# Spacing of the indirect gathers and scatters on the GpSimd queue in an RG-LRU plus mixture-of-experts kernel

A Trainium2 kernel in raw Bass, reviewed for correctness before it was run.

## The reference

~~~python
import numpy as np
import jax
import jax.numpy as jnp
def _softmax(x, axis=-1):
    return jax.nn.softmax(x, axis=axis)
def _gelu(x):
    return jax.nn.gelu(x, approximate=True)
def _silu(x):
    return jax.nn.silu(x)
def _sigmoid(x):
    return jax.nn.sigmoid(x)
def _layernorm(x, axis=-1, eps=1e-05):
    m = jnp.mean(x, axis=axis, keepdims=True)
    v = jnp.var(x, axis=axis, keepdims=True)
    return (x - m) / jnp.sqrt(v + eps)
def _scatter_add(tgt, idx, src, axis=0):
    return tgt.at[idx].add(src)
def _segment_sum(src, seg, n):
    return jax.ops.segment_sum(src, seg, n)
kernel_name = 'mk_prb_d1_jaxref_r8_05ca56'
def setup_inputs(seed: int=0):
    np.random.seed(seed)
    _w = jnp.asarray
    def _L0_attn_setup():
        import jax, jax.numpy as jnp
        import numpy as np
        EPS = 1e-06
        def _causal_depthwise_conv(x, conv_w, conv_b):
            B, L, d = x.shape
            lhs = jnp.transpose(x, (0, 2, 1))
            out = jax.lax.conv_general_dilated(lhs, conv_w, window_strides=(1,), padding=[(3, 0)], feature_group_count=d, dimension_numbers=('NCH', 'OIH', 'NCH'))
            out = out + conv_b[None, :, None]
            return jnp.transpose(out, (0, 2, 1))
        key = jax.random.key(seed)
        ks = jax.random.split(key, 8)
        B, L, d = (4, 512, 128)
        x = jax.random.normal(ks[0], (B, L, d), dtype=jnp.float32)
        conv_w = jax.random.normal(ks[1], (d, 1, 4), dtype=jnp.float32) * 0.02
        conv_b = jnp.zeros((d,), dtype=jnp.float32)
        lim = 1.0 / np.sqrt(d)
        W_r = jax.random.uniform(ks[2], (d, d), jnp.float32, -lim, lim)
        b_r = jax.random.uniform(ks[3], (d,), jnp.float32, -lim, lim)
        W_i = jax.random.uniform(ks[4], (d, d), jnp.float32, -lim, lim)
        b_i = jax.random.uniform(ks[5], (d,), jnp.float32, -lim, lim)
        log_a = jnp.full((d,), 7.5, dtype=jnp.float32)
        W_out = jax.random.uniform(ks[6], (d, d), jnp.float32, -lim, lim)
        gamma = jnp.ones((d,), dtype=jnp.float32)
        return {'x': x, 'conv_w': conv_w, 'conv_b': conv_b, 'W_r': W_r, 'b_r': b_r, 'W_i': W_i, 'b_i': b_i, 'log_a': log_a, 'W_out': W_out, 'gamma': gamma}
    _L0_attn_in = _L0_attn_setup()
    def _L0_ffn_setup():
        import math
        import jax, jax.numpy as jnp
        import numpy as np
        B, S, D, F, E = (8, 256, 128, 512, 8)
        CAPACITY_FACTOR = 1.0
        key = jax.random.key(seed)
        k1, k2, k3, k4 = jax.random.split(key, 4)
        x = jax.random.normal(k1, (B, S, D), dtype=jnp.float32)
        Wr = jax.random.normal(k2, (D, E), dtype=jnp.float32) * (1.0 / math.sqrt(D))
        W1 = jax.random.normal(k3, (E, D, F), dtype=jnp.float32) * (1.0 / math.sqrt(D))
        W2 = jax.random.normal(k4, (E, F, D), dtype=jnp.float32) * (1.0 / math.sqrt(F))
        return {'x': x, 'Wr': Wr, 'W1': W1, 'W2': W2}
    _L0_ffn_in = _L0_ffn_setup()
    _d = {'L0_attn_x': _L0_attn_in['x'], 'L0_attn_conv_w': _L0_attn_in['conv_w'], 'L0_attn_conv_b': _L0_attn_in['conv_b'], 'L0_attn_W_r': _L0_attn_in['W_r'], 'L0_attn_b_r': _L0_attn_in['b_r'], 'L0_attn_W_i': _L0_attn_in['W_i'], 'L0_attn_b_i': _L0_attn_in['b_i'], 'L0_attn_log_a': _L0_attn_in['log_a'], 'L0_attn_W_out': _L0_attn_in['W_out'], 'L0_attn_gamma': _L0_attn_in['gamma'], 'L0_ffn_Wr': _L0_ffn_in['Wr'], 'L0_ffn_W1': _L0_ffn_in['W1'], 'L0_ffn_W2': _L0_ffn_in['W2']}
    _x0 = _d['L0_attn_x']
    _d['L0_attn_x'] = jax.random.normal(jax.random.fold_in(jax.random.key(seed), 1), (16, 256, 128), dtype=_x0.dtype)
    del _x0
    return _d
def reference(L0_attn_x, L0_attn_conv_w, L0_attn_conv_b, L0_attn_W_r, L0_attn_b_r, L0_attn_W_i, L0_attn_b_i, L0_attn_log_a, L0_attn_W_out, L0_attn_gamma, L0_ffn_Wr, L0_ffn_W1, L0_ffn_W2):
    def _L0_attn_ref(x, conv_w, conv_b, W_r, b_r, W_i, b_i, log_a, W_out, gamma):
        import jax, jax.numpy as jnp
        import numpy as np
        EPS = 1e-06
        def _causal_depthwise_conv(x, conv_w, conv_b):
            B, L, d = x.shape
            lhs = jnp.transpose(x, (0, 2, 1))
            out = jax.lax.conv_general_dilated(lhs, conv_w, window_strides=(1,), padding=[(3, 0)], feature_group_count=d, dimension_numbers=('NCH', 'OIH', 'NCH'))
            out = out + conv_b[None, :, None]
            return jnp.transpose(out, (0, 2, 1))
        B, L, d = x.shape
        x_conv = _causal_depthwise_conv(x, conv_w, conv_b)
        r_t = jax.nn.sigmoid(x_conv @ W_r.T + b_r)
        i_t = jax.nn.sigmoid(x_conv @ W_i.T + b_i)
        a_base = jax.nn.sigmoid(log_a)
        a_t = a_base[None, None, :] ** (8.0 * r_t)
        inp = i_t * x_conv
        scale = jnp.sqrt(jnp.clip(1.0 - a_t * a_t, 0.0))
        def step(h, ab):
            a, b = ab
            h = a * h + b
            return (h, h)
        xs = (jnp.moveaxis(a_t, 1, 0), jnp.moveaxis(scale * inp, 1, 0))
        h0 = jnp.zeros((B, d), dtype=x.dtype)
        _, hs = jax.lax.scan(step, h0, xs)
        out = jnp.moveaxis(hs, 0, 1)
        out = out @ W_out.T
        rms = jax.lax.rsqrt(jnp.mean(out * out, axis=-1, keepdims=True) + EPS)
        return out * rms * gamma
    def _L0_ffn_ref(x, Wr, W1, W2):
        import math
        import jax, jax.numpy as jnp
        import numpy as np
        B, S, D, F, E = (8, 256, 128, 512, 8)
        CAPACITY_FACTOR = 1.0
        b, s, d = x.shape
        t = b * s
        cap = max(math.ceil(t * CAPACITY_FACTOR / E), 1)
        xf = x.reshape(t, d)
        probs = jax.nn.softmax(xf.astype(jnp.float32) @ Wr, axis=-1)
        eidx = jnp.argmax(probs, axis=-1)
        p_tok = jnp.take_along_axis(probs, eidx[:, None], axis=1)[:, 0]
        onehot = jax.nn.one_hot(eidx, E, dtype=jnp.int32)
        rank_all = jnp.cumsum(onehot, axis=0) - onehot
        rank = jnp.take_along_axis(rank_all, eidx[:, None], axis=1)[:, 0]
        keep = rank < cap
        slot = jnp.where(keep, rank, cap)
        dispatch = jnp.zeros((E, cap + 1), dtype=jnp.int32).at[eidx, slot].set(jnp.arange(t, dtype=jnp.int32))
        valid = jnp.zeros((E, cap + 1), dtype=bool).at[eidx, slot].set(keep)
        dispatch = dispatch[:, :cap]
        valid = valid[:, :cap]
        xe = xf[dispatch]
        h = jnp.maximum(jnp.einsum('ecd,edf->ecf', xe, W1), 0.0)
        ye = jnp.einsum('ecf,efd->ecd', h, W2)
        pe = p_tok[dispatch]
        ye = ye * (pe * valid.astype(ye.dtype))[:, :, None]
        y = jnp.zeros((t, d), dtype=x.dtype).at[dispatch.reshape(-1)].add(ye.reshape(E * cap, d).astype(x.dtype))
        return y.reshape(b, s, d)
    x = L0_attn_x
    xn = _layernorm(x, axis=-1)
    x = x + _L0_attn_ref(xn, L0_attn_conv_w, L0_attn_conv_b, L0_attn_W_r, L0_attn_b_r, L0_attn_W_i, L0_attn_b_i, L0_attn_log_a, L0_attn_W_out, L0_attn_gamma) + _L0_ffn_ref(xn, L0_ffn_Wr, L0_ffn_W1, L0_ffn_W2)
    return x
_drawn_inputs = setup_inputs
def setup_inputs(seed=0):
    import zlib
    import numpy as np
    out = dict(_drawn_inputs(seed))
    spreads = {'L0_attn_conv_b': (0.0, 0.1), 'L0_attn_log_a': (7.5, 0.2), 'L0_attn_gamma': (1.0, 0.2)}
    factors = {'L0_attn_W_r': 6.597, 'L0_attn_b_r': 8.0, 'L0_attn_b_i': 2.676}
    for name, (base, spread) in spreads.items():
        noise = np.random.default_rng([zlib.crc32(name.encode()), seed]).standard_normal(out[name].shape)
        drawn = base * np.exp(spread * noise) if base else spread * noise
        out[name] = jnp.asarray(drawn.astype(out[name].dtype))
    for name, factor in factors.items():
        out[name] = (out[name] * factor).astype(out[name].dtype)
    return out
~~~

## The kernel before

This version passed the check below.

Parts that the change does not touch are left out, as marked.

~~~python
from contextlib import ExitStack
import concourse.bass as bass
from concourse import mybir
F32 = mybir.dt.float32
I32 = mybir.dt.int32
F16 = mybir.dt.float16
F32R = mybir.dt.float32r
ALU = mybir.AluOpType
ACT = mybir.ActivationFunctionType
AX_X = mybir.AxisListType.X
P = 128
B, L, D = 16, 256, 128
T = B * L
E, F = 8, 512
CAP = T // E
C = 4
TC = T // C
SC = TC // L
NH = 8
HT = T // NH
NT = T // P
KF = F // P
WW = F + KF * D
ST = CAP // P
NS = E * ST
TAPS = 4
LN_EPS = 1e-5
RMS_EPS = 1e-6
LOGA_FLOOR = -20.0
ROUND = 1.5 * 2.0 ** 30
WR_T, WI_T, WO_T = 0, D, 2 * D
ROUTER = 3 * D
CONV_W = ROUTER + E
CONV_B, BIAS_R, BIAS_I, LOG_A = (CONV_W + TAPS + i for i in range(4))
NPAR = LOG_A + 1
def rglru_moe_kernel(nc, x, params, gamma, weights, xn_rows, y_rows, out):
    x_rows = x.rearrange("b l d -> (b l) d")
    out_rows = out.rearrange("b l d -> (b l) d")
    def tile_rows(dram, t0, nt):
        return dram[t0 * P:(t0 + nt) * P, :].rearrange("(t p) d -> p t d", p=P)
    def own_rows(dram, t0, nt):
        return dram[0:T, :].rearrange("(p t) d -> p t d", t=NT)[:, t0:t0 + nt, :]
    def tiles(buf, t0, nt):
        return buf[:, t0 * D:(t0 + nt) * D].rearrange("p (t d) -> p t d", d=D)
    with ExitStack() as ctx:
        def sb(name, shape, dt=F32):
            return ctx.enter_context(nc.sbuf_tensor(name, shape, dt))
        def psum(name):
            return ctx.enter_context(nc.psum_tensor(name, [P, 512], F32))
        def sem(name):
            return ctx.enter_context(nc.semaphore(name))
        par = sb("par", [P, NPAR])
        gam = sb("gam", [P, D])
        w_raw = sb("w_raw", [P, E, WW])
        w_hi = sb("w_hi", [P, 2, F], F32R)
        w_lo = sb("w_lo", [P, 2, F], F32R)
        x_tok = sb("x_tok", [P, NT * D])
        xn_tok = sb("xn_tok", [P, NT * D])
        xnT = sb("xnT", [P, T])
        xc = sb("xc", [P, T])
        dec = sb("dec", [P, T])
        inp = sb("inp", [P, T])
        sca = sb("sca", [P, T])
        h_sb = sb("h_sb", [P, KF * CAP])
        xg_hi = sb("xg_hi", [P, CAP], F32R)
        xg_lo = sb("xg_lo", [P, CAP], F32R)
        ident = sb("ident", [P, P])
        diag = sb("diag", [P, TAPS, P])
        ones = sb("ones", [P, P], F16)
        later = sb("later", [P, P], F16)
        offset = sb("offset", [P, E * NT], F16)
        tok_id = sb("tok_id", [P, NT], F16)
        block_id = sb("block_id", [P, ST, NT], F16)
        slot_in = sb("slot_in", [P, ST])
        spare = sb("spare", [P, E, ST])
        emask = sb("emask", [P, NT, E])
        tmask = sb("tmask", [P, E, NT])
        eps = sb("eps", [P, 3])
        quarter = eps[:, 2:3]
        stats = sb("stats", [P, NT, 3])
        std = sb("std", [P, NT])
        rstd = sb("rstd", [P, NT])
        nmr = sb("nmr", [P, NT])
        half_b = sb("half_b", [P, 2])
        lna = sb("lna", [P, 8])
        top = sb("top", [P, NT])
        eq = sb("eq", [P, NT, E])
        nth = sb("nth", [P, NT, E])
        shifted = sb("shifted", [P, NT, E])
        onehot = sb("onehot", [P, E, NT], F16)
        run = sb("run", [P, E, NT], F16)
        picked = sb("picked", [P, E, NT])
        rank = sb("rank", [P, NT])
        hi16 = sb("hi16", [P, NT], F16)
        lo16 = sb("lo16", [P, NT], F16)
        in_block = sb("in_block", [P, ST, NT], F16)
        block_val = sb("block_val", [P, ST, NT], F16)
        hi_val = sb("hi_val", [P, E, ST, NT], F16)
        low_eq = sb("low_eq", [P, P, NT], F16)
        empty = sb("empty", [P, E, ST])
        dump = sb("dump", [P, E, ST])
        idx_in = sb("idx_in", [P, NS], I32)
        idx_out = sb("idx_out", [P, NS], I32)
        keep = sb("keep", [P, NT])
        prob = sb("prob", [P, NT])
        sq = sb("sq", [P, D])
        ssq = sb("ssq", [P, NT])
        rms = sb("rms", [P, NT])
        values = inp[:, T // 2:T].bitcast(F16).rearrange("p (v t) -> p v t", t=NT)
        zeros = sca[:, 0:TC]
        gathered = xn_tok
        hs = xnT
        attn = sca
        ybuf = dec
        bank = [psum(f"bank{i}") for i in range(8)]
        tp = [bank[0], bank[1]]
        conv_bank = [bank[2], bank[3]]
        gate = [bank[4], bank[5]]
        hbank = [bank[0], bank[1], bank[2]]
        xg_bank = bank[3]
        tb = bank[6]
        logits = bank[6][:, 0:NT * E]
        table = bank[6][:, 0:NS]
        before = bank[7][:, 0:E * NT]
        totals = bank[7][:, E * NT:E * NT + E]
        obank = [bank[4], bank[5], bank[7]]
        def tile_of(e, s):
            if e == E - 1 and s >= 1:
                return hbank[s - 1][:, 0:D]
            return tb[:, s * D:(s + 1) * D]
        UNITS = ((0, 4), (4, 4), (8, 8), (16, 8), (24, 8))
        NU = len(UNITS)
        x_in = [sem(f"x_in{u}") for u in range(NU)]
        par_in = sem("par_in")
        gam_in = sem("gam_in")
        w_in = [sem(f"w_in{e}") for e in range(E)]
        zeroed = sem("zeroed")
        zero_out = sem("zero_out")
        xn_out = sem("xn_out")
        eps_done = sem("eps_done")
        ident_done = sem("ident_done")
        fill = sem("fill")
        consts = sem("consts")
        masks = sem("masks")
        valued = sem("valued")
        diag_done = sem("diag_done")
        coef = sem("coef")
        lna_act = sem("lna_act")
        stat_done = sem("stat_done")
        std_done = sem("std_done")
        rstd_done = sem("rstd_done")
        nmr_done = sem("nmr_done")
        norm_dve = sem("norm_dve")
        norm_act = sem("norm_act")
        norm_pool = sem("norm_pool")
        tp_done = sem("tp_done")
        xnT_act = sem("xnT_act")
        xnT_dve = sem("xnT_dve")
        logits_done = sem("logits_done")
        route = sem("route")
        onehot_done = sem("onehot_done")
        run_done = sem("run_done")
        before_done = sem("before_done")
        shift_done = sem("shift_done")
        exp_done = sem("exp_done")
        hi_done = sem("hi_done")
        low_done = sem("low_done")
        table_done = sem("table_done")
        dump_done = sem("dump_done")
        idx_done = sem("idx_done")
        prob_done = sem("prob_done")
        conv_mm = sem("conv_mm")
        conv_act = sem("conv_act")
        conv_dve = sem("conv_dve")
        gate_mm = sem("gate_mm")
        gate_free = sem("gate_free")
        decay_done = sem("decay_done")
        square_done = sem("square_done")
        clip_done = sem("clip_done")
        scale_done = sem("scale_done")
        gated_done = sem("gated_done")
        input_done = sem("input_done")
        scan_done = sem("scan_done")
        o_mm = sem("o_mm")
        ssq_done = sem("ssq_done")
        rms_std = sem("rms_std")
        rms_done = sem("rms_done")
        attn_done = sem("attn_done")
        sum_done = sem("sum_done")
        gather_in = [sem(f"gather_in{e}") for e in range(E)]
        w_hi_done = sem("w_hi_done")
        w_lo_done = sem("w_lo_done")
        xg_tp = sem("xg_tp")
        xg_done = sem("xg_done")
        xg_lo_done = sem("xg_lo_done")
        h_mm = sem("h_mm")
        h_done = sem("h_done")
        y_mm = sem("y_mm")
        y_done = sem("y_done")
        scattered = sem("scattered")
        y_in = [sem(f"y_in{n}") for n in range(NH)]
        weighed = sem("weighed")
        final_done = sem("final_done")
        stored = sem("stored")
        block = ctx.enter_context(nc.Block())
        POOL_TILES = (2, 3, 6, 7, 10, 11, 14, 15, 18, 19, 23, 26, 27, 31)
        ACT_TILES = (0, 1, 4, 5, 8, 9, 13, 16, 17, 22, 25)
        DVE_TILES = (12, 20, 21, 24, 28, 29, 30)
        DVE_HALVES = (7,)
        PE_CONV = 3
        def normalised(eng, n):
            for done, mine in ((norm_dve, DVE_TILES), (norm_act, ACT_TILES), (norm_pool, POOL_TILES)):
                count = sum(t < 4 * (n + 1) for t in mine)
                if count:
                    eng.wait_ge(done, count)
        def transposed(eng, n):
            if n in DVE_HALVES:
                eng.wait_ge(xnT_dve, sum(m <= n for m in DVE_HALVES))
            else:
                eng.wait_ge(xnT_act, n + 1 - sum(m <= n for m in DVE_HALVES))
        def convolved(eng, n):
            if n < PE_CONV:
                eng.wait_ge(conv_act, n + 1)
            else:
                eng.wait_ge(conv_dve, TAPS * (1 + (n - PE_CONV + 1) // 2))
        PE_AFTER_TABLE = "gates0"
        PE_AT = {0: "gates1", 1: "gates3", 4: "project0", 5: "project2", 6: "project4", 7: "project6 project7"}
        PE_AFTER = {0: "gates2", 4: "project1", 5: "project3", 6: "project5"}
        ACT_AT = {0: "decay0 gates1", 1: "gates3", 2: "decay3", 3: "scale1", 7: "squares6 squares7"}
        ACT_AFTER = {0: "gates2 decay1", 1: "decay2", 2: "scale0", 3: "scale2 scale3", 4: "squares0 squares1",
                     5: "squares2 squares3", 6: "squares4 squares5"}
        DVE_AT = {0: "gated0 clip0", 1: "gated1", 2: "gated3 clip2"}
        DVE_LATE = {1: "clip1 gated2", 2: "clip3", 3: "recur0 recur1", 4: "recur2 recur3", 5: "rows0 rows1",
                    6: "rows2 rows3 rows4", 7: "rows5 rows6 rows7"}
        DVE_AFTER = {}
        def stages(plan, e, names):
            for word in plan.get(e, "").split():
                stage = word.rstrip("0123456789")
                names[stage](int(word[len(stage):]))
        @block.sync
        def _(sp):
            for u, (t0, nt) in enumerate(UNITS):
                sp.dma_start(tiles(x_tok, t0, nt), tile_rows(x_rows, t0, nt)).then_inc(x_in[u], 16)
            for e in range(2):
                sp.dma_start(w_raw[:, e, :], weights[:, e * WW:(e + 1) * WW]).then_inc(w_in[e], 16)
            for u, (t0, nt) in enumerate(UNITS):
                normalised(sp, (t0 + nt) // 4 - 1)
                sp.dma_start(own_rows(xn_rows, t0, nt), tiles(xn_tok, t0, nt)).then_inc(xn_out, 16)
            sp.wait_ge(zeroed, 1)
            for c in range(C):
                sp.dma_start(y_rows[c * TC:(c + 1) * TC, :].rearrange("(p j) d -> p (j d)", p=P),
                             zeros).then_inc(zero_out, 16)
            for e in range(2, E):
                sp.dma_start(w_raw[:, e, :], weights[:, e * WW:(e + 1) * WW]).then_inc(w_in[e], 16)
            sp.wait_ge(scattered, 16 * NS)
            for n in range(NH):
                sp.dma_start(tiles(ybuf, 4 * n, 4), own_rows(y_rows, 4 * n, 4)).then_inc(y_in[n], 16)
            for n in range(0, NH, 2):
                sp.wait_ge(final_done, n + 1)
                sp.dma_start(tile_rows(out_rows, 4 * n, 4), tiles(ybuf, 4 * n, 4)).then_inc(stored, 16)
            sp.wait_ge(stored, 16 * NH)
        @block.gpsimd
        def _(pool):
            g = nc.gpsimd
            exact = dict(allow_small_or_imprecise_dtypes=True)
            g.memset(eps[:, 0:1], LN_EPS).then_inc(eps_done, 1)
            g.memset(eps[:, 1:2], RMS_EPS).then_inc(eps_done, 1)
            g.memset(eps[:, 2:3], 0.25).then_inc(eps_done, 1)
            g.memset(ident[:, :], 0.0).then_inc(fill, 1)
            g.memset(ones[:, :], 1.0).then_inc(fill, 1)
            g.memset(later[:, :], 0.0).then_inc(fill, 1)
            pool.wait_ge(fill, 1)
            g.affine_select(out=ident[:, :], in_=ident[:, :], compare_op=ALU.not_equal, fill=1.0, base=0,
                            pattern=[[-1, P]], channel_multiplier=1).then_inc(ident_done, 1)
            pool.wait_ge(fill, 3)
            g.affine_select(out=later[:, :], in_=later[:, :], compare_op=ALU.is_ge, fill=-1.0, base=0,
                            pattern=[[1, P]], channel_multiplier=-1).then_inc(consts, 1)
            g.iota(tok_id[:, :], [[1, NT]], base=-T // 2, channel_multiplier=NT, **exact).then_inc(consts, 1)
            g.iota(block_id[:, :, :], [[P, ST], [0, NT]], base=0, channel_multiplier=0, **exact).then_inc(consts, 1)
            g.iota(slot_in[:, :], [[P, ST]], base=0, channel_multiplier=1, **exact).then_inc(consts, 1)
            g.iota(spare[:, :, :], [[CAP, E], [P, ST]], base=T // 2, channel_multiplier=1,
                   **exact).then_inc(consts, 1)
            def normalise(u):
                t0, nt = UNITS[u]
                pool.wait_ge(nmr_done, u + 1)
                for t in range(t0, t0 + nt):
                    if t in POOL_TILES:
                        g.tensor_scalar(xn_tok[:, t * D:(t + 1) * D], x_tok[:, t * D:(t + 1) * D], rstd[:, t:t + 1],
                                        nmr[:, t:t + 1], ALU.mult, ALU.add).then_inc(norm_pool, 1)
            def number(part):
                v0, v1 = part * P // 4, (part + 1) * P // 4
                g.iota(values[:, v0:v1, :], [[1, P // 4], [0, NT]], base=v0, channel_multiplier=0,
                       **exact).then_inc(valued, 1)
            number(0)
            normalise(0)
            number(1)
            normalise(1)
            pool.wait_ge(par_in, 16)
            pool.wait_ge(ident_done, 1)
            for k in range(TAPS):
                g.tensor_scalar(diag[:, k, :], ident[:, :], par[:, CONV_W + k:CONV_W + k + 1], 0.0, ALU.mult,
                                ALU.add).then_inc(diag_done, 1)
            normalise(2)
            normalise(3)
            normalise(4)
            number(2)
            number(3)
            def gather(e):
                for s in range(e * ST, (e + 1) * ST):
                    g.indirect_dma_start(gathered[:, s * D:(s + 1) * D], None, xn_rows,
                                         bass.IndirectOffsetOnAxis(ap=idx_in[:, s:s + 1], axis=0)
                                         ).then_inc(gather_in[e], 16)
            def scatter(e):
                for s in range(e * ST, (e + 1) * ST):
                    pool.wait_ge(y_done, s + 1 if e == E - 1 else ST * (e + 1))
                    g.indirect_dma_start(y_rows, bass.IndirectOffsetOnAxis(ap=idx_out[:, s:s + 1], axis=0),
                                         gathered[:, s * D:(s + 1) * D], None).then_inc(scattered, 16)
            pool.wait_ge(xn_out, 16 * NU)
            pool.wait_ge(tp_done, NH)
            pool.wait_ge(idx_done, 1)
            def pause():
                pool.nop(cycle_cnt=720)
            AHEAD = 4
            for e in range(AHEAD):
                gather(e)
                pause()
            pool.wait_ge(idx_done, 2)
            pool.wait_ge(zero_out, 16 * C)
            for e in range(E):
                scatter(e)
                pause()
                if e + AHEAD < E:
                    gather(e + AHEAD)
                    pause()
        @block.tensor
        def _(pe):
            mm = nc.tensor.matmul
            pe.wait_ge(ident_done, 1)
            for _ in range(24):
                mm(bank[7][:, 0:P], ident[:, :], ident[:, :], start=True, stop=True)
            def router(n):
                if n == 0:
                    pe.wait_ge(par_in, 16)
                transposed(pe, n)
                for t in range(4 * n, 4 * n + 4):
                    last = mm(logits[:, t * E:(t + 1) * E], xnT[:, t * P:(t + 1) * P],
                              par[:, ROUTER:ROUTER + E], start=True, stop=True)
                last.then_inc(logits_done, 1)
            for n in range(NH):
                normalised(pe, n)
                if n >= 2:
                    transposed(pe, n - 2)
                for i in range(4):
                    t = 4 * n + i
                    last = nc.tensor.transpose(tp[n % 2][:, i * P:(i + 1) * P],
                                               xn_tok[:, t * D:(t + 1) * D], ident[:, :])
                last.then_inc(tp_done, 1)
                if n >= 1:
                    router(n - 1)
            router(NH - 1)
            def conv(n, first, last_tap):
                if n == 0 and first == 0:
                    pe.wait_ge(diag_done, TAPS)
                elif n >= 2 and first == 0:
                    pe.wait_ge(conv_act, n - 1)
                cols = slice(n * HT, (n + 1) * HT)
                bnk = conv_bank[n % 2][:, :]
                src = xnT[:, cols].rearrange("d (s l) -> d s l", l=L)
                dst = bnk.rearrange("d (s l) -> d s l", l=L)
                for back in range(first, last_tap):
                    if back == 0:
                        ins = mm(bnk, diag[:, TAPS - 1, :], xnT[:, cols], start=True, stop=False)
                    else:
                        ins = mm(dst[:, :, back:], diag[:, TAPS - 1 - back, :], src[:, :, 0:L - back],
                                 start=False, stop=(back == TAPS - 1))
                if last_tap == TAPS:
                    ins.then_inc(conv_mm, 1)
            def gate_half(c, i):
                n = 4 * c + i
                convolved(pe, 2 * c + i % 2)
                if n >= 2:
                    pe.wait_ge(gate_free, n - 1)
                w = WR_T if i < 2 else WI_T
                mm(gate[n % 2][:, :], par[:, w:w + D], xc[:, c * TC + (i % 2) * HT:c * TC + (i % 2 + 1) * HT],
                   start=True, stop=True).then_inc(gate_mm, 1)
            def gates(c):
                for i in range(4):
                    gate_half(c, i)
            conv(0, 0, 2)
            pe.wait_ge(masks, 3)
            pe.wait_ge(consts, 5)
            mm(before, ones[:, :], offset[:, :], start=True, stop=False)
            pe.wait_ge(onehot_done, 1)
            mm(before, later[:, :], onehot[:, :, :].rearrange("p e t -> p (e t)"), start=False, stop=False)
            pe.wait_ge(run_done, 1)
            mm(before, ones[:, :], run[:, :, :].rearrange("p e t -> p (e t)"), start=False,
               stop=True).then_inc(before_done, 1)
            mm(totals, ones[:, :], run[:, :, NT - 1], start=True, stop=True).then_inc(before_done, 1)
            conv(0, 2, TAPS)
            conv(1, 0, 2)
            pe.wait_ge(shift_done, 1)
            pe.wait_ge(hi_done, 1)
            for t in range(NT):
                if t % (NT // 4) == 0:
                    pe.wait_ge(low_done, t // (NT // 4) + 1)
                last = mm(table, low_eq[:, :, t], hi_val[:, :, :, t].rearrange("p e s -> p (e s)"),
                          start=(t == 0), stop=(t == NT - 1))
            last.then_inc(table_done, 1)
            conv(1, 2, TAPS)
            conv(2, 0, TAPS)
            def turn(e):
                pe.wait_ge(gather_in[e], 16 * ST)
                if e == 0:
                    pe.wait_ge(conv_act, PE_CONV)
                else:
                    pe.wait_ge(xg_lo_done, e)
                for i in range(ST):
                    s = e * ST + i
                    last = nc.tensor.transpose(xg_bank[:, i * P:(i + 1) * P],
                                               gathered[:, s * D:(s + 1) * D], ident[:, :])
                last.then_inc(xg_tp, 1)
            def up(e):
                pe.wait_ge(xg_lo_done, e + 1)
                pe.wait_ge(w_lo_done, e + 1)
                for k in range(KF):
                    n = e * KF + k
                    if n >= 3:
                        pe.wait_ge(h_done, n - 2)
                    b = hbank[n % 3][:, :]
                    w = slice(k * P, (k + 1) * P)
                    mm(b, w_hi[:, e % 2, w], xg_hi[:, :], start=True, stop=False)
                    mm(b, w_hi[:, e % 2, w], xg_lo[:, :], start=False, stop=False)
                    mm(b, w_lo[:, e % 2, w], xg_hi[:, :], start=False, stop=True).then_inc(h_mm, 1)
            def down(e):
                if e == 0:
                    pe.wait_ge(idx_done, 2)
                else:
                    pe.wait_ge(y_done, ST * e)
                for s in range(ST):
                    for k in range(KF):
                        if s == 0:
                            pe.wait_ge(h_done, KF * e + k + 1)
                        last = mm(tile_of(e, s), h_sb[:, k * CAP + s * P:k * CAP + (s + 1) * P],
                                  w_raw[:, e, F + k * D:F + (k + 1) * D], start=(k == 0), stop=(k == KF - 1))
                    if s == ST - 1 or e == E - 1:
                        last.then_inc(y_mm, 1)
            def project(n):
                pe.wait_ge(scan_done, n // 2 + 1)
                if n >= 3:
                    pe.wait_ge(attn_done, 4 * (n - 2))
                else:
                    pe.wait_ge(gate_free, 4 * C)
                    pe.wait_ge(dump_done, 1)
                for i in range(4):
                    t = 4 * n + i
                    last = mm(obank[n % 3][:, i * D:(i + 1) * D], hs[:, t * P:(t + 1) * P],
                              par[:, WO_T:WO_T + D], start=True, stop=True)
                last.then_inc(o_mm, 1)
            names = {"gates": gates, "project": project}
            stages({0: PE_AFTER_TABLE}, 0, names)
            turn(0)
            up(0)
            for e in range(E):
                if e + 1 < E:
                    turn(e + 1)
                down(e)
                stages(PE_AT, e, names)
                if e + 1 < E:
                    up(e + 1)
                stages(PE_AFTER, e, names)
        @block.scalar
        def _(act):
            a = nc.scalar.activation
            act.dma_start(par[:, :], params).then_inc(par_in, 16)
            act.dma_start(gam[:, :], gamma.partition_broadcast(P)).then_inc(gam_in, 16)
            nc.scalar.preload_act_table_set("sqrt_and_others")
            def root(u):
                t0, nt = UNITS[u]
                if u == 0:
                    act.wait_ge(eps_done, 3)
                act.wait_ge(stat_done, (t0 + nt) // 2)
                a(std[:, t0:t0 + nt], stats[:, t0:t0 + nt, 2], ACT.Sqrt, bias=eps[:, 0:1],
                  scale=1.0 / D).then_inc(std_done, 1)
            def normalise(u):
                t0, nt = UNITS[u]
                act.wait_ge(nmr_done, u + 1)
                for t in range(t0, t0 + nt):
                    if t in ACT_TILES:
                        a(xn_tok[:, t * D:(t + 1) * D], x_tok[:, t * D:(t + 1) * D], ACT.Identity,
                          scale=rstd[:, t:t + 1], bias=nmr[:, t:t + 1]).then_inc(norm_act, 1)
            def untile(n):
                act.wait_ge(tp_done, n + 1)
                a(xnT[:, n * HT:(n + 1) * HT], tp[n % 2][:, :], ACT.Copy).then_inc(xnT_act, 1)
            root(0)
            root(1)
            normalise(0)
            normalise(1)
            untile(0)
            root(2)
            untile(1)
            normalise(2)
            root(3)
            untile(2)
            normalise(3)
            root(4)
            untile(3)
            normalise(4)
            untile(4)
            untile(5)
            untile(6)
            nc.scalar.preload_act_table_set("natural_log_exp_and_others")
            act.wait_ge(coef, 1)
            a(lna[:, 1:2], lna[:, 0:1], ACT.Exp, scale=-1.0).then_inc(lna_act, 1)
            act.wait_ge(shift_done, 1)
            a(shifted[:, :, :], shifted[:, :, :], ACT.Exp).then_inc(exp_done, 1)
            def biased(n):
                act.wait_ge(conv_mm, n + 1)
                a(xc[:, n * HT:(n + 1) * HT], conv_bank[n % 2][:, :], ACT.Identity,
                  bias=par[:, CONV_B:CONV_B + 1]).then_inc(conv_act, 1)
            def gates(c):
                if c == 0:
                    act.wait_ge(coef, 4)
# ... lines 523 to 825 left out
def kernel(**inputs):
# ... lines 827 to 843 left out
    args = [nc.dram_tensor(n, v.shape, mybir.dt.from_np(v.dtype), kind="ExternalInput").ap()
            for n, v in arrays.items()]
    xn_rows = nc.dram_tensor("xn_rows", (T, D), F32, kind="Internal").ap()
    y_rows = nc.dram_tensor("y_rows", (2 * T, D), F32, kind="Internal").ap()
    out = nc.dram_tensor("out_0", (B, L, D), F32, kind="ExternalOutput").ap()
# ... lines 849 to 852 left out
~~~

## The change

The GpSimd queue issues four-tile bursts of indirect gathers and scatters and leaves a short gap after each burst. This version makes the gap out of engine work: each pause clears a dedicated [128, 512] fp32 scratch tile on GpSimd instead of running a 720-cycle sequencer nop. The scratch tile has no other use, so the data flow, semaphores and burst order stay as they were.

~~~diff
--- before.py
+++ after.py
@@ -106,8 +106,9 @@
         sq = sb("sq", [P, D])
         ssq = sb("ssq", [P, NT])
         rms = sb("rms", [P, NT])
         values = inp[:, T // 2:T].bitcast(F16).rearrange("p (v t) -> p v t", t=NT)
+        pad = sb("pad", [P, 512])
         zeros = sca[:, 0:TC]
         gathered = xn_tok
         hs = xnT
         attn = sca
@@ -318,9 +319,9 @@
             pool.wait_ge(xn_out, 16 * NU)
             pool.wait_ge(tp_done, NH)
             pool.wait_ge(idx_done, 1)
             def pause():
-                pool.nop(cycle_cnt=720)
+                g.memset(pad[:, :], 0.0)
             AHEAD = 4
             for e in range(AHEAD):
                 gather(e)
                 pause()
~~~

## The check

The check is the build for the chip, then a run in the instruction-level simulator with its race detector on. The run must end, and the outputs must be finite and agree with the reference within bounds. The ways it can end:

A. it passes
B. a data race: two accesses to the same memory (SBUF, PSUM or DRAM) that nothing orders, a PSUM bank conflict among them
C. a semaphore race: a wait that different increments can meet, or an increment or clear that is not ordered with a wait and can change what the wait sees
D. deadlock or hang: instructions wait on each other for ever, whether the build finds the cycle, the simulator stops, or the run times out
E. NaN or inf turns up in an output or on the way
F. wrong values: finite, but they differ from the reference by more than the check allows
G. a read of memory that was never written or still holds another tile's data, or an access out of bounds
H. the build refuses the kernel: no space, an operand or instruction that the hardware rules do not allow, or a check of the builder such as low-precision accumulation
I. the chip stops the program with an error

## The review, before the run

The edit adds one SBUF tensor, `pad = sb("pad", [P, 512])`, and replaces `pool.nop(cycle_cnt=720)` with `g.memset(pad[:, :], 0.0)`. Computed values can change only if `pad` overlaps something, if the build refuses it, or if the kernel relied on timing.

**Same-engine writes to `pad` (least trusted).**
- `pause()` runs 4 times in the `AHEAD` loop, 8 times after `scatter(e)` and 4 times after `gather(e + AHEAD)`. That makes 16 memsets of the same bytes.
- None carries `then_inc`, and no wait covers an earlier memset. The first four are separated only by DMA issues. Later waits on `idx_done`, `zero_out` and `y_done` say nothing about a memset's completion.
- All 16 are therefore write-after-write pairs ordered by the GpSimd queue alone.
- The Trainium skill's GPSIMD page says consecutive Pool instructions are no barrier between the eight cores. The hazard it names is a core reading partitions that a different core wrote.
- Here each core rewrites its own 16 partitions in queue order, always with 0.0, and nothing reads `pad`.
- The kernel waits for same-engine read-after-write, as in `pool.wait_ge(fill, 1)` before the in-place `affine_select`. That is a different hazard.
- The PE warm-up writes `bank[7][:, 0:P]` 24 times with no wait and passed. It is weaker evidence, because PE completes matmuls in order.
- The single `sq` scratch of [P, D] suggests repeated discard writes on one engine, but its users are in the omitted lines. A detector that demands a semaphore for every same-engine overwrite would report a data race here.

**SBUF space.**
- The seven [P, 4096] fp32 buffers take 114,688 bytes per partition.
- `w_raw` takes 32,768, `w_hi` and `w_lo` 8,192, `h_sb` 8,192, `low_eq` 8,192, and `xg_hi` with `xg_lo` 4,096.
- The remaining small tensors bring the old total to about 194,756 bytes. `pad` adds 2,048, giving about 196,804.
- The skill's SBUF page gives roughly 208 KiB usable on trn2, or 212,992 bytes. Alignment rounding over some sixty tensors adds under 2 KiB, so it fits. It would exceed only the 192 KiB trn1 figure.

**Aliasing.** `pad` is its own allocation in the ExitStack and stays live to the end. It is not a view of `inp`, `sca` or `xn_tok`, so it cannot touch `values`, `zeros` or `gathered`.

**Gather and scatter ordering.**
- Gathers still follow `xn_out`, `tp_done` and `idx_done`.
- Each expert has its own `gather_in[e]`, and PE waits `16 * ST`.
- Scatters wait on `y_done` and on `zero_out` at `16 * C`.
- The final reader waits `scattered` at `16 * NS`, matching 8 × 4 scatters.
- None of these counted on the nop, which carried no increment.

**Semaphore counts.** The memset increments nothing, so every count against its wait is unchanged.

**Timing.**
- The nop lasted 720 cycles at 1.2 GHz, or 600 ns.
- A 512-element memset at about one element per cycle takes about 430 ns plus dispatch.
- It occupies the GpSimd datapath and the write port shared with VectorE. A VectorE instruction in a two-port mode may block until it ends, which delays it without forming a cycle. The memset itself waits on no semaphore while it holds the port.

**Tail.** The last `pause()` follows `scatter(7)`. Its memset needs no consumer, and SP still waits for `stored`.

**Operand rules.** The memset writes fp32 to an aligned SBUF tile on all 128 partitions and touches no PSUM. GpSimd memsets of this kind already appear on `ident` and `ones`. `pad` and `g` are both in scope where `pause` runs.

**Numerics and uninitialised reads.** `pad` is never read, and no operand of the computation changes.

The only open suspicion is how strictly the detector treats same-engine overwrites. In-order writes by the same cores, with no reader, make acceptance more likely than refusal.

A: 64%, B: 25%, C: 1%, D: 2%, E: 1%, F: 2%, G: 1%, H: 3%, I: 1%

Forecast: A

## The result

The version failed with a data race.

~~~text
RaceCondition: Single-core race (core 0)
WRITE(pad) without proper synchronization with prior op WRITE(pad) which is Pool instruction #44, but this WRITE is only synchronized with Pool instructions through #39.
Prior Instruction I-170 :  PL Memset out=[dt.float32@pad_set:[[512, 128], [1, 512]]] mode=Const constant=0 
Current Instruction I-183 :  PL Memset out=[dt.float32@pad_set:[[512, 128], [1, 512]]] mode=Const constant=0 
~~~

## The repair

A later version passed the same check. Against the failing version:

~~~diff
--- before.py
+++ after.py
@@ -193,18 +193,19 @@
         w_lo_done = sem("w_lo_done")
         xg_tp = sem("xg_tp")
         xg_done = sem("xg_done")
         xg_lo_done = sem("xg_lo_done")
         h_mm = sem("h_mm")
         h_done = sem("h_done")
         y_mm = sem("y_mm")
         y_done = sem("y_done")
         scattered = sem("scattered")
+        paused = sem("paused")
         y_in = [sem(f"y_in{n}") for n in range(NH)]
         weighed = sem("weighed")
         final_done = sem("final_done")
         stored = sem("stored")
         block = ctx.enter_context(nc.Block())
         POOL_TILES = (2, 3, 6, 7, 10, 11, 14, 15, 18, 19, 23, 26, 27, 31)
         ACT_TILES = (0, 1, 4, 5, 8, 9, 13, 16, 17, 22, 25)
         DVE_TILES = (12, 20, 21, 24, 28, 29, 30)
         DVE_HALVES = (7,)
@@ -313,20 +314,23 @@
                                          ).then_inc(gather_in[e], 16)
             def scatter(e):
                 for s in range(e * ST, (e + 1) * ST):
                     pool.wait_ge(y_done, s + 1 if e == E - 1 else ST * (e + 1))
                     g.indirect_dma_start(y_rows, bass.IndirectOffsetOnAxis(ap=idx_out[:, s:s + 1], axis=0),
                                          gathered[:, s * D:(s + 1) * D], None).then_inc(scattered, 16)
             pool.wait_ge(xn_out, 16 * NU)
             pool.wait_ge(tp_done, NH)
             pool.wait_ge(idx_done, 1)
+            pauses = [0]
             def pause():
-                g.memset(pad[:, :], 0.0)
+                g.memset(pad[:, :], 0.0).then_inc(paused, 1)
+                pauses[0] += 1
+                pool.wait_ge(paused, pauses[0])
             AHEAD = 4
             for e in range(AHEAD):
                 gather(e)
                 pause()
             pool.wait_ge(idx_done, 2)
             pool.wait_ge(zero_out, 16 * C)
             for e in range(E):
                 scatter(e)
                 pause()
~~~

## Which parts matter

Each of these was run through the same check:

- only the part of the repair at lines 202 to 202 (from `y_in = [sem(f"y_in{n}") for n in range(NH)]`) of the failing version: failed with a data race, as before

## Why

**The fault.** `pause()` now issues `g.memset(pad[:, :], 0.0)`. The loops call it 16 times: four times in the `AHEAD` loop, eight times after `scatter(e)`, and four times after `gather(e + AHEAD)`. Every call writes the same bytes of `pad`. No call increments a semaphore, and Pool never waits for an earlier memset of `pad` to complete.

The waits that do stand between some calls are on `idx_done`, `zero_out` and `y_done`. The memsets increment none of these. The gathers and scatters increment `gather_in[e]` and `scattered` on DMA completion, and Pool waits on neither. The last engine work on the Pool queue that increments anything is `number(3)`, through `valued`. Every memset of `pad` comes after it.

**How the message arises.** For these Pool writes the detector asked for a proven completion of the earlier write before a later write of the same bytes. Its text says the current write "is only synchronized with Pool instructions through #39", while the earlier write of `pad` is #44.

The gap of five fits one reading. With `ST = 4`, #39 is `number(3)`, #40 to #43 are the four DMAs of `gather(0)`, and #44 is the first pause. The racing write would then be the second pause.

The absolute numbers are not settled. Counted from the printed block without waits, `number(3)` is the 34th Pool instruction. The chain through which `idx_done` would vouch for `number(3)` lies in omitted lines. The fault does not depend on this reading, because the next pause has no proof of completion whichever pair is reported.

**The repair.** The memset gains `.then_inc(paused, 1)`. `pauses[0] += 1` counts the calls as the code is built, and `pool.wait_ge(paused, pauses[0])` follows at once. The 16 waits ask for 1, 2, … 16, and each target equals the number of memsets issued so far. Each memset is therefore complete before Pool goes on to the next gather, scatter or pause.

This is a real ordering edge from each write to the next, so it cures the race the check defines and does not hide it. `paused = sem("paused")` only provides the semaphore. Run alone, that line failed with the same data race, so the increment and wait inside `pause()` carry the cure, with `pauses` supplying the target. Every line of the repair belongs to it. The increment without the wait was not run.

Going back to `pool.nop(cycle_cnt=720)` also avoids the fault, since the version before the change passed. A nop writes no memory.

**Not settled.** No run shows how long the pauses last in either form, or whether the gap between bursts is needed at all.

## On a chip

Harm on a chip is unlikely: every memset writes 0.0 to `pad`, nothing reads `pad`, and by the Trainium skill's GPSIMD page each core takes its own 16 partitions of every instruction and begins the next only after finishing its share. This rests on that page and the code. No chip run is shown.

## The review in hindsight

The review named the cause and called it the least trusted place, with write-after-write pairs "ordered by the GpSimd queue alone" (16 memsets make 15 consecutive pairs). It still gave B 25% and forecast A.

The review was right that `pool.wait_ge(fill, 1)` before the in-place `affine_select` serves a read-after-write. That instruction reads `ident`, but it also writes it (`out=ident[:, :]`), after a Pool memset of the same bytes. It is a Pool overwrite of a Pool write, and it waits; since the read needs the wait in any case, this does not show what the detector asks of a bare overwrite. The same holds for `later` after `pool.wait_ge(fill, 3)`.

The step that went wrong is the unchecked assumption that the detector accepts program order on this engine: "In-order writes by the same cores, with no reader, make acceptance more likely than refusal." Its one passing precedent, the 24 warm-up matmuls into `bank[7]`, is on PE, and it had itself marked that as weaker.

The printed Pool block should have moved the odds. `eps` columns, `diag` taps, `values` quarters and `xn_tok` tiles are all written at distinct addresses, and the only engine rewrites come after a `fill` wait. So the Pool block of the version that passed holds no unwaited engine overwrite, and gave no precedent for acceptance.

## What to carry to other kernels

When a delay that writes nothing is replaced by an instruction that writes a scratch tile on an engine other than PE, count how often that tile is rewritten and find the semaphore wait or explicit drain between each pair. On GpSimd this check did not take queue order as synchronization, even for equal values that nothing reads. Precedents should come from the same engine: unwaited repeated PSUM writes by matmuls passed here, while repeated Pool memsets did not.
